# A change to a kernel

A Trainium2 kernel in raw Bass for eight cores. Each change is traced through the code before it is run; then its result is given, and at the end why.

## The inputs

From the reference program:

~~~python
kernel_name = 'mk_seq_preln_d2_jaxref_r8_130f69'
~~~

The reference program's inputs, by name, type and shape, before any split over the cores:

~~~text
L0_attn_x: float32 [2, 1024, 256]
L0_attn_wq: float32 [256, 256]
L0_attn_wk: float32 [256, 256]
L0_attn_wv: float32 [256, 256]
L0_attn_wo: float32 [256, 256]
L0_ffn_w1: float32 [682, 256]
L0_ffn_w3: float32 [682, 256]
L0_ffn_w2: float32 [256, 682]
L1_attn_Wq: float32 [256, 2048]
L1_attn_Wk: float32 [256, 512]
L1_attn_Wv: float32 [256, 512]
L1_attn_Wo: float32 [2048, 256]
L1_attn_bo: float32 [256]
L1_ffn_U: float32 [8, 256, 64]
L1_ffn_V: float32 [8, 64, 256]
L1_ffn_W1: float32 [256, 256]
L1_ffn_b1: float32 [256]
L1_ffn_W2: float32 [256, 8]
L1_ffn_b2: float32 [8]
~~~

## The kernel

This version passes the check below. Parts that the changes do not touch are left out, as marked.

~~~python
import concourse.bass as bass
from concourse import mybir
from contextlib import ExitStack
FP32 = mybir.dt.float32
FP32R = mybir.dt.float32r
BF16 = mybir.dt.bfloat16
ALU = mybir.AluOpType
ACT = mybir.ActivationFunctionType
AXIS = mybir.AxisListType
P = 128
BATCH, SEQ, DM = 2, 1024, 256
CORES = 8
SHARE = CORES // BATCH
TT = SEQ // P
NB = SEQ // P
OWN = SEQ // SHARE
OT = OWN // P
OB = P // SHARE
KC = DM // P
# ... lines 20 to 23 left out
HC = -(-HID // P)
# ... lines 25 to 36 left out
def row_norm(nc, ctx, name, tensors, x, tiles, xh, xl):
# ... lines 38 to 41 left out
    return dict(rows, x=x, tiles=tiles, per=per, groups=tiles // per,
                slices=[slice(at, at + per) for at in range(0, tiles, per)])
def measure_rows(nc, dve, rows, t):
    group = t // rows["per"]
    tiles, mean_var = rows["slices"][group], rows["mean_var"]
    last = nc.vector.bn_stats(rows["stats"][:, t, :], rows["x"][:, t, :])
    if t + 1 < tiles.stop:
        return
    done = 3 * group
    last.then_inc(rows["measured"], 1)
    dve.wait_ge(rows["measured"], done + 1)
    for n in range(tiles.start, tiles.stop):
        last = nc.vector.bn_aggr(mean_var[:, n, :], rows["stats"][:, n, :])
    last.then_inc(rows["measured"], 1)
    dve.wait_ge(rows["measured"], done + 2)
# ... lines 57 to 69 left out
        last = nc.vector.tensor_scalar(xn[:, n, :], rows["x"][:, t, :], rows["mean_var"][:, t, 0:1],
                                       rows["rstd"][:, t:t + 1], ALU.subtract, ALU.mult)
# ... lines 72 to 83 left out
        last = nc.scalar.activation(rows["xh"][:, c, group_columns(rows, group)], banks[:, c, 0:rows["per"] * P], ACT.Copy)
# ... lines 85 to 89 left out
        last = nc.vector.tensor_tensor(rows["xl"][:, c, cols], banks[:, c, 0:rows["per"] * P], rows["xh"][:, c, cols],
                                       ALU.subtract)
    last.then_inc(rows["low_ready"], 1)
def split_weight(nc, pool, loaded, high_done, split, nth, raw, high, low):
    pool.wait_ge(loaded, 16)
    nc.gpsimd.tensor_copy(high, raw).then_inc(high_done, 1)
    pool.wait_ge(high_done, nth)
    nc.gpsimd.tensor_tensor(low, raw, high, ALU.subtract).then_inc(split, 1)
def three_pass(nc, out, pairs, low_wait=None):
    terms = [(a, bh) for (ah, al), (bh, bl) in pairs for a in (ah, al)]
    first_low = len(terms)
    terms += [(ah, bl) for (ah, al), (bh, bl) in pairs]
    for n, (a, b) in enumerate(terms):
        if n == first_low and low_wait:
# ... lines 104 to 125 stand in the diff
    def score_banks():
        if next_couple == 0:
            return [(4, 5)]
        spare = range(2, 4) if next_max[0] > last_unit else ()
        return [tuple(sorted([*spare, 4, 5, 6], key=lambda b: (bank_free[b], b))[:2])]
    def take(entry, banks):
        taken[entry] = (banks, tuple(reader[b] for b in banks))
    def homes(entry):
        first = 0 if entry[0] in ("out", "pair") and next_max[0] > last_unit and next_couple < len(couples) else 2
# ... lines 135 to 152 stand in the diff
        elif not turns:
            pending += [(max(now, ready_tail(entry)), 3, entry) for entry in tail if ready_tail(entry) is not None][:1]
        if pending:
            pending = [(max(ready, pick(homes(entry))[0]), rank, entry) for ready, rank, entry in pending]
            start, _, entry = min(pending, key=lambda p: (p[0], p[1]))
            choices.append((start, 2, "item", entry))
        if to_project:
            choices.append((max(pe, to_project[0][1]), 0, "pair", to_project[0][0]))
        if next_couple < len(couples) and next_project == projections:
            cu, kb, pair, per, q0 = couples[next_couple]
            g = group_of[cu, kb]
            if cu in max_at and g - 4 < next_mix:
                freed = pick(score_banks())[0] if next_couple else evacuated[-1]
                choices.append((max(pe, freed, max_at[cu]), 1, "couple", next_couple))
        if next_mix < len(groups) and next_couple > groups[next_mix][3]:
            gu, kb, q0, last = groups[next_mix]
            start = max(pe, exp_end[2 * last + 1] + HOP)
            if kb == 0 and gu > 0:
                start = max(start, out_at[gu - 1])
            behind = group_of[couples[min(next_couple, len(couples) - 1)][:2]] - next_mix
            choices.append((start, 0 if behind >= 3 else 4, "mix", next_mix))
# ... lines 174 to 190 stand in the diff
            take(("couple", what), banks)
            pe = start + scores_cost(per, 512 - q0, kb >= 4 * units[cu][1])
            g = group_of[cu, kb]
            for par in range(2):
                act = max(act, pe + HOP, mix_end[g - 4] + HOP if g >= 4 else 0.0) + per * (512 - q0) * ACT_COLUMN + 170.0
                exp_end.append(act + HOP / 2)
                bank_free[banks[par]], reader[banks[par]] = exp_end[-1], ("exp", 2 * what + par)
            next_couple += 1
        elif kind == "mix":
            gu, kb, q0, last = groups[what]
            order.append(("mix", what))
            pe = start + (512 - q0) * MIX_COLUMN + 80.0
            mix_end.append(pe)
            next_mix += 1
            if kb + 1 == 4 * units[gu][1] + 4:
                act = max(act, pe + HOP) + 600.0
                out_at[gu] = act + HOP
                outs.append(gu)
        elif kind == "pair":
            order.append(("pair", what))
            pe = start + 1720.0
            to_project.pop(0)
            dve = max(dve, pe + HOP) + 2000.0
            slot_free[what_slot[what]] = dve + HOP
            for b in taken["pair", what][0]:
                bank_free[b] = dve + HOP
        else:
            order.append(("item", *what))
# ... lines 219 to 221 left out
            if name == "max":
                qb, s, width, pair, per = maxes[units[u][1]][i]
                pe = start + scores_cost(per, width, s == units[u][1])
                dve = max(dve, pe + HOP) + 2 * per * width * DVE_COLUMN + 130.0
                next_max = [u, i + 1]
                if i + 1 == len(maxes[units[u][1]]):
                    dve += 500.0
                    neg_at[u] = dve + HOP
                    turns.append(u)
                    next_max = [u + 1, 0]
            elif name == "turn":
                pe = start + 150.0
                dve = max(dve, pe + HOP) + 350.0
                max_at[what[1]] = dve + MAX_LAG
                turns.remove(what[1])
            elif name == "out":
                pe = start + 600.0
                dve = max(dve, pe + HOP) + 800.0
                out_done[what[1]] = dve + HOP
                outs.remove(what[1])
            elif name == "scale":
# ... lines 243 to 248 stand in the diff
                to_project.append((what[1], act + HOP))
                what_slot[what[1]] = n
                tail.remove(what)
            slot_free[n] = dve + HOP if name != "pair" else float("inf")
# ... lines 253 to 255 left out
def layer0_attention(nc, rows, next_rows, x_dram, ident, tables_dram, psum, weights_dram, wo0, wo_sb, ternary, scales):
    QUAD, PAIRS, HALVES = 4, H0 // 2, SEQ // 512
    QUADS = H0 // QUAD
    UNITS = [(quad, half) for quad in range(QUADS) for half in range(HALVES)]
    NU = len(UNITS)
# ... lines 261 to 265 left out
    with ExitStack() as ctx:
        sb = lambda n, s, d=FP32: ctx.enter_context(nc.sbuf_tensor(f"a0_{n}", s, d))
        sem = lambda n: ctx.enter_context(nc.semaphore(f"a0_{n}"))
        q3 = sb("q3", [P, HALVES, PAIRS, 512], FP32R)
        k3 = sb("k3", [P, PAIRS, SEQ], FP32R)
        probs = sb("probs", [P, GROUP_SLOTS, QUAD, 512])
# ... lines 272 to 274 left out
        raw = [sb(f"raw{n}", [P, HC * DM]) for n in range(3)]
        mask_q, mask_k, eye = sb("mask_q", [P, 2, P], BF16), sb("mask_k", [P, 2, P], BF16), sb("eye", [P, TILE], BF16)
        part_max = sb("part_max", [P, 2, HALVES, 2, 2, 4])
        neg_max = sb("neg_max", [P, 4 * QUAD])
        max_parts_sb = [sb(f"max_{part}", [4 * QUAD, P], FP32R) for part in ("high", "low")]
        recip = sb("recip", [P, 2, 4, QUAD])
# ... lines 281 to 288 left out
        part_of = lambda quad, part: parts[quad // 2][part][:, quad % 2, :]
# ... lines 290 to 295 left out
        x_in = [sem(f"x_in{n}") for n in range(TT // 2)]
        weight_in = [sem(f"weight_in{n}") for n in range(2)]
        raw_in = [sem(f"raw_in{n}") for n in range(3)]
        moved = [sem(f"moved{n}") for n in range(QUADS + 1)]
        (ones_set, tables_in, tables_made, made, values_set, wo_in, warm, product, high_done, low_done, values_copied, ones_in,
         filled, free, neg_ready, max_copied, max_rows, scores_ready, exps_done, mixes_done, outs_copied, recip_done,
         turned, copied, projected, added, summed, scaled, sign_steps, signs_done) = map(sem, (
             "ones_set", "tables_in", "tables_made", "made", "values_set", "wo_in", "warm", "product", "high_done", "low_done",
             "values_copied", "ones_in", "filled", "free", "neg_ready", "max_copied", "max_rows", "scores_ready", "exps_done",
             "mixes_done", "outs_copied", "recip_done", "turned", "copied", "projected", "added", "summed", "scaled",
# ... lines 306 to 311 stand in the diff
                for s in range(half + 1):
                    width = 512 if s < half else P * (qb + 1)
                    per = 2 if width <= 256 else 1
                    out += [(qb, s, width, pair, per) for pair in range(0, 2, per)]
# ... lines 316 to 323 left out
        MAXES = [max_parts(half) for half in range(HALVES)]
        COUPLES = [(u, *part) for u, (_, half) in enumerate(UNITS) for part in couple_parts(half)]
        GROUPS = []
        for c, (u, kb, _, _, q0) in enumerate(COUPLES):
            if GROUPS and GROUPS[-1][:2] == (u, kb):
                GROUPS.pop()
            GROUPS.append((u, kb, q0, c))
        group_of = {(u, kb): g for g, (u, kb, _, _) in enumerate(GROUPS)}
        blocks = lambda u: 4 * UNITS[u][1] + 4
        mixes_upto = lambda u: group_of[u, blocks(u) - 1] + 1
        Q, K = range(2)
        QK, V = range(2)
        PROJECTIONS = [(QK, 0, 0), (V, None, 0), (V, None, 1), (QK, 0, 1), (V, None, 2), (V, None, 3)]
        PROJECTIONS += [(QK, quad, half) for quad in range(1, QUADS) for half in range(HALVES)]
        NP = len(PROJECTIONS)
        split_items = [n for n, (w, _, _) in enumerate(PROJECTIONS) if w != V]
        value_items = [n for n, (w, _, _) in enumerate(PROJECTIONS) if w == V]
# ... lines 341 to 347 stand in the diff
        def slot(n):
            at = banks_of(*ITEMS[n])
            return psum[:, at[0]:at[-1] + 1:max(1, at[-1] - at[0]), :]
        score_bank = lambda c, par, n: psum[:, banks_of("couple", c)[par], 0:n]
        OUT = 7
        proj_bank = lambda n: psum[:, 4 + n % 4, :]
# ... lines 354 to 366 stand in the diff
                    at = TILE * which + HD0 * hh
                    cols = slice(512 * halves[0], 512 * halves[-1] + 512)
                    src = part_of(quad, part)[at:at + HD0, cols].bitcast(FP32)
                    for block_row in (((0, 2), (1,)), ((0, 1), (2,)))[which][part]:
                        to = slice(TILE * (hh % 2) + HD0 * block_row, TILE * (hh % 2) + HD0 * block_row + HD0)
                        pair = 2 * quad + hh // 2
                        if which == K:
# ... lines 374 to 380 stand in the diff
                for par in parities:
                    for part in range(2):
                        at = TILE * par + MAX_ROW + part
                        issuer.dma_start(q3[at:at + 1, half, 2 * quad:2 * quad + 2, :].rearrange("r h n -> r (h n)").bitcast(FP32),
                                         max_parts_sb[part][2 * QUAD * par:2 * QUAD * par + 2 * QUAD, :].bitcast(FP32))\
                            .then_inc(max_rows, 16)
            @block.sync
            def _(sp):
# ... lines 389 to 392 left out
                for to, of in zip(stage, tables_dram):
                    sp.dma_start(to, of).then_inc(tables_in, 16)
                sp.wait_ge(ones_set, 1)
                for par in range(2):
# ... lines 397 to 404 stand in the diff
                sp.dma_start(wo_sb, wo0).then_inc(wo_in, 16)
# ... lines 406 to 416 stand in the diff
            def _(pool):
                nc.gpsimd.memset(ident[:, :], 0.0).then_inc(made, 1)
                pool.wait_ge(made, 1)
                nc.gpsimd.affine_select(out=ident[:, :], in_=ident[:, :], compare_op=ALU.not_equal, fill=1.0, base=0,
                                        pattern=[[-1, P]], channel_multiplier=1).then_inc(made, 1)
                nc.gpsimd.memset(values[:, :, :, HD0:HD0 + 1], 1.0).then_inc(values_set, 1)
                pool.wait_ge(tables_in, 48)
# ... lines 424 to 429 stand in the diff
                    nc.gpsimd.tensor_scalar(raw[n][:, :], raw[n][:, :], minus_half[:, n:n + 1], None, ALU.is_lt)\
                        .then_inc(sign_steps, 1)
                    pool.wait_ge(sign_steps, 2 * n + 2)
                    nc.gpsimd.tensor_tensor(signs, signs, raw[n][:, :], ALU.subtract).then_inc(signs_done, 1)
            @block.vector
            def _(dve):
                def split(n):
                    w, quad, half = PROJECTIONS[n]
                    if w == V:
                        return
                    high, low = (part_of(quad, part)[:, own_cols(half)] for part in range(2))
                    dve.wait_ge(high_done, split_nth[n])
                    nc.vector.tensor_tensor(low.bitcast(FP32R), proj_bank(n), high, ALU.subtract).then_inc(low_done, 1)
                def take_max(n, u, i):
                    qb, s, width, pair, per = MAXES[UNITS[u][1]][i]
                    scores = slot(n)[:, :, 0:per * width].rearrange("p b (h n) -> p b h n", h=per)
                    nc.vector.reduce_max(part_max[:, u % 2, s, :, pair:pair + per, qb], scores, AXIS.X).then_inc(free, 1)
                    if i + 1 < len(MAXES[UNITS[u][1]]):
                        return
                    dve.wait_ge(free, n + 1)
                    segs = UNITS[u][1] + 1
                    nc.vector.tensor_reduce(neg_max[:, :], part_max[:, u % 2, 0:segs, :, :, :].rearrange("p s a b q -> p (a b q) s"),
                                            axis=AXIS.X, op=ALU.max, negate=True).then_inc(neg_ready, 1)
                def turn_max(n, u):
                    if u > 0:
                        dve.wait_ge(max_rows, 64 * u)
                    turned_max, (high, low) = slot(n)[0:4 * QUAD, 0, 0:P], max_parts_sb
# ... lines 457 to 460 left out
                    dve.sem_inc(free, 1)
                def take_out(n, u):
                    quad, half = UNITS[u]
                    view = slot(n)[:, 0, :].rearrange("p (b h d) -> p b h d", b=4, h=QUAD)
# ... lines 465 to 472 stand in the diff
                def sum_magnitudes(n):
                    dve.wait_ge(raw_in[n], 16)
                    nc.vector.tensor_reduce(sums[:, n:n + 1], raw[n][:, :], axis=AXIS.X, op=ALU.add,
                                            apply_absolute_value=True).then_inc(summed, 1)
                def take_scale(n, which):
                    at = slice(which, which + 1)
                    nc.vector.tensor_scalar(scales[:, at], slot(n)[:, 0, 0:1], 1.0 / (HID * DM), None, ALU.mult).then_inc(scaled, 1)
                    dve.wait_ge(scaled, 3 * which + 1)
                    nc.vector.tensor_scalar(half_scale[:, at], scales[:, at], 0.5, None, ALU.mult).then_inc(scaled, 1)
                    nc.vector.tensor_scalar(minus_half[:, at], scales[:, at], -0.5, None, ALU.mult).then_inc(scaled, 1)
# ... lines 483 to 495 left out
                for group in range(2):
                    for t in range(4 * group, 4 * group + 4):
                        if t % 2 == 0:
                            dve.wait_ge(x_in[t // 2], 16)
                        measure_rows(nc, dve, rows, t)
# ... lines 501 to 507 stand in the diff
                    elif kind == "item":
                        n = number[tuple(rest)]
                        dve.wait_ge(filled, n + 1)
                        {"max": take_max, "turn": turn_max, "out": take_out, "scale": take_scale, "pair": add_pair}[rest[0]](n, *rest[1:])
                        if rest == ["out", LAST]:
# ... lines 513 to 516 left out
            def _(act):
                def evacuate(n):
                    w, quad, at = PROJECTIONS[n]
                    act.wait_ge(product, n + 1)
                    if w == V:
                        if value_nth[n] == 1:
                            act.wait_ge(values_set, 1)
                        nc.scalar.activation(values[:, 2 * at:2 * at + 2, :, 0:HD0],
                                             proj_bank(n).rearrange("p (t h d) -> p t h d", t=2, h=H0), ACT.Copy)\
                            .then_inc(values_copied, 1)
                    else:
                        nc.scalar.activation(part_of(quad, 0)[:, own_cols(at)].bitcast(FP32R), proj_bank(n), ACT.Copy)\
                            .then_inc(high_done, 1)
                def exps(c):
                    u, kb, pair, per, q0 = COUPLES[c]
                    g = group_of[u, kb]
# ... lines 533 to 540 left out
                def copy_out(u):
# ... lines 542 to 546 left out
                    nc.scalar.activation(out_sb[:, u % 2, :], psum[:, OUT, :], ACT.Copy).then_inc(outs_copied, 1)
                act.wait_ge(warm, 1)
                nc.scalar.activation(small[:, 1:2], small[:, 0:1], ACT.Sqrt)
                root_rows(nc, act, rows, 0)
                high_rows(nc, act, rows, 0, NORM_BANKS[0])
# ... lines 552 to 558 stand in the diff
                            move(act, 0, (half,), K, part, heads)
                    elif kind == "couple":
                        if rest[0] == 0:
                            put_max(act, 0, (0,))
                        exps(*rest)
                    elif kind == "mix":
                        u, kb = GROUPS[rest[0]][:2]
# ... lines 566 to 569 left out
                    elif kind == "item" and rest[0] == "pair":
                        j = rest[1]
# ... lines 572 to 577 left out
            def _(pe):
                def scores(u, banks, mask, kb, qb, s, pair, per, width, n_rows, queries_move):
                    quad, half = UNITS[u]
                    for i in range(per):
                        at = 2 * quad + pair + i
# ... lines 583 to 590 left out
                        if mask is None:
                            continue
# ... lines 593 to 600 left out
                def wait_banks(*what):
                    for reader in BANKS[what][1]:
                        if reader is None:
                            continue
# ... lines 605 to 609 left out
                def item(n, kind, of, i=None):
                    bank = slot(n)
                    wait_banks(*ITEMS[n])
                    if kind == "max":
                        quad, half = UNITS[of]
                        if (of, i) == (0, 0):
# ... lines 616 to 622 stand in the diff
                    elif kind == "turn":
                        pe.wait_ge(neg_ready, of + 1)
                        last = nc.tensor.transpose(bank[0:4 * QUAD, 0, 0:P], neg_max[:, :], ident[:, :])
                    elif kind == "out":
                        pe.wait_ge(outs_copied, of + 1)
                        for b in range(4):
                            last = nc.tensor.transpose(bank[:, 0, b * P:b * P + P], out_sb[:, of % 2, b * P:b * P + P], ident[:, :])
                    elif kind == "scale":
                        pe.wait_ge(summed, of + 1)
                        last = nc.tensor.matmul(bank[:, 0, 0:1], ones[:, :], sums[:, of:of + 1], start=True, stop=True)
                    else:
                        pe.wait_ge(free, number["out", NU - 2 + of // 2] + 1)
                        for t in range(2 * of, 2 * of + 2):
# ... lines 636 to 650 left out
                def couple(c):
                    u, kb, pair, per, q0 = COUPLES[c]
                    if c == 0:
                        pe.wait_ge(low_done, len(split_items))
                        pe.wait_ge(values_copied, len(value_items))
# ... lines 656 to 661 left out
                    diagonal = kb >= 4 * UNITS[u][1]
                    scores(u, banks, mask_k if diagonal else None, kb, None, None, pair, per, width, ROWS, True)\
                        .then_inc(scores_ready, 1)
                def mix(g):
                    u, kb, q0, last_couple = GROUPS[g]
# ... lines 667 to 669 left out
                    for h in range(QUAD):
                        last = nc.tensor.matmul(psum[32 * h:32 * h + HD0 + 1, OUT, q0:512],
                                                values[:, kb, QUAD * UNITS[u][0] + h, :], probs[:, g % GROUP_SLOTS, h, q0:512],
                                                start=(kb == 0), stop=(kb + 1 == blocks(u)))
                    last.then_inc(mixes_done, 1)
# ... lines 675 to 689 stand in the diff
                        pe.wait_ge(rows["high_ready"], at // 2 + 1)
                        for t in range(2 * at, 2 * at + 2):
                            for k in range(KC):
                                last = nc.tensor.matmul(bank[:, DM * (t % 2):DM * (t % 2) + DM], xt[:, k, t * P:t * P + P],
# ... lines 694 to 703 stand in the diff
                for group in range(2):
                    turn_rows(nc, pe, rows, group, xn[group], ident, NORM_BANKS[group])
                    if group == 0:
                        keep_busy(5, 3)
# ... lines 708 to 715 stand in the diff
                            turn_rows(nc, pe, next_rows, 0, next_xn, ident, LAST_NORM)
                    elif kind == "couple":
                        couple(*rest)
# ... lines 719 to 726 stand in the diff
    x = rows["x"]
    with ExitStack() as ctx:
        sb = lambda n, s, d=FP32: ctx.enter_context(nc.sbuf_tensor(f"f0_{n}", s, d))
        sem = lambda n: ctx.enter_context(nc.semaphore(f"f0_{n}"))
        xh, xl = rows["xh"], rows["xl"]
        scale_out = scales[:, 3:4]
# ... lines 733 to 736 left out
        zeros_set = sem("zeros_set")
        (scale_ready, up_ready, gates_done, products_done, high_done, hidden_done, downs_done, out_ready,
         added) = map(sem, ("scale_ready", "up_ready", "gates_done", "products_done",
# ... lines 740 to 746 left out
        with nc.Block() as block:
# ... lines 748 to 755 left out
            def _(dve):
# ... lines 757 to 759 left out
                nc.vector.tensor_tensor(scale_out, scales[:, 1:2], scales[:, 2:3], ALU.mult).then_inc(scale_ready, 1)
# ... lines 761 to 793 left out
            def _(act):
                root_rows(nc, act, rows, 1)
                for i in range(BLOCKS):
                    for c in range(HC):
                        n = i * HC + c
                        act.wait_ge(up_ready, 2 * n + 1)
                        nc.scalar.activation(gate[:, c % 2, :], psum[:, UP[0] + c % 2, :], ACT.Silu,
                                             scale=scales[:, 0:1]).then_inc(gates_done, 1)
# ... lines 802 to 816 left out
            def _(pe):
                def up(i, c, w):
# ... lines 819 to 824 left out
                    terms = [(k, part) for k in range(KC) for part in (xh, xl)]
                    for m, (k, part) in enumerate(terms):
                        last = nc.tensor.matmul(psum[:, UP[w] + c % 2, :], signs[w][:, k, c * P:c * P + P],
                                                part[:, k, i * 512:i * 512 + 512], start=(m == 0),
                                                stop=(m == len(terms) - 1))
                    last.then_inc(up_ready, 1)
                def down(i, c):
# ... lines 832 to 839 left out
                    for t in range(4):
                        for n, part in enumerate((hidden_h, hidden_l)):
                            last = nc.tensor.matmul(out_bank(t), part[:, c, t * P:t * P + P], signs[2][:, c, :], start=False,
# ... lines 843 to 862 left out
def layer1_attention(nc, rows, next_rows, own, ident, psum, arena, queries, keys_hh, keys_la, wv_parts, wk_parts, wq_parts, wo1, bias, aux, scales, out_bank,
# ... lines 864 to 867 left out
    NS = len(CHUNKS)
    STEPS = G1 * NS
    chunk_of = {kb: c for c, chunk in enumerate(CHUNKS) for kb in chunk}
    at_block = [REP * sum(width(b) for b in range(kb)) for kb in range(NB + 1)]
    blocks_upto = lambda c: CHUNKS[c][-1] + 1
    with ExitStack() as ctx:
        sb = lambda n, s, d=FP32: ctx.enter_context(nc.sbuf_tensor(f"a1_{n}", s, d))
        sem = lambda n: ctx.enter_context(nc.semaphore(f"a1_{n}"))
# ... lines 876 to 893 left out
        aux_in, key_aux_in, zeros_in = map(sem, ("aux_in", "key_aux_in", "zeros_in"))
        wo_in = [sem(f"wo_in{n}") for n in range(2)]
# ... lines 896 to 901 left out
        taken, biased, completed = map(sem, ("taken", "biased", "completed"))
        expert_in = [sem(f"expert_in{n}") for n in range(len(expert_weights))]
# ... lines 904 to 911 left out
        (value_filled, values_done, item_filled, scores_ready, tanhs_done, exps_done, masks_done,
         mixes_done, adds_done, recip_done, context_done, wo_added, rotated, roped, summed, high_done, split_done,
         placed, setup) = map(sem, (
             "value_filled", "values_done", "item_filled", "scores_ready", "tanhs_done", "exps_done",
             "masks_done", "mixes_done", "adds_done", "recip_done", "context_done", "wo_added", "rotated", "roped",
             "summed", "high_done", "split_done", "placed", "setup"))
        queries_in = [sem(f"queries_in{n}") for n in range(2)]
        keys_in = [sem(f"keys_in{half}") for half in range(2)]
        flat = psum[:, :, :].rearrange("p a b -> p (a b)")
        SLOT = lambda s: 1024 * (s % 2)
        OUT = lambda g: 4 + g % 2
# ... lines 923 to 927 left out
        SETUP, RECIP_STEPS = 1, 3
        WARM = 9
        expert_high, expert_low = sem("expert_high"), sem("expert_low")
        LATE_BLOCK = CHUNKS[NS - 2][0]
        LATE_STEP = STEPS - 2
        splits = [(n, k) for n, (raw, _, _) in enumerate(expert_weights) for k in range(raw.shape[1])]
# ... lines 934 to 941 left out
        for g in range(G1):
            if g // 2 + 1 < G1 // 2:
                step_items[max(1, NS * g + K_AT)].append(("k", g // 2 + 1, g % 2))
            if g + 2 < G1:
                step_items[NS * g + Q_AT].append(("q", g + 2))
            if g < LAST:
                for kind, at, late_at in (("den", DEN_AT, 5), ("wo", WO_AT, 7)):
                    step_items[NS * (g + 1) + (at if g + 1 < LAST else late_at)].append((kind, g))
# ... lines 950 to 972 left out
        def place_keys(sp, pair, half):
# ... lines 974 to 979 left out
            move = lambda to, of: sp.dma_start(to.bitcast(FP32), of.bitcast(FP32)).then_inc(keys_in[half], 16)
            sp.wait_ge(high_done, r + 1)
            for a in range(2):
                move(hh[a][AWAY[a], cols], hi[HOME[a], :])
            if (pair, half) == (0, 0):
                return
            for a in range(2):
                move(hh[a][HOME[a], cols], hi[HOME[a], :])
            sp.wait_ge(split_done, r + 1)
            for a in range(2):
                move(la[a][HOME[a], cols], lo[HOME[a], :])
# ... lines 991 to 999 left out
        def place_queries(sp, g):
# ... lines 1001 to 1005 left out
            def move(rows, part, a, of):
                sp.dma_start(queries[g % 2][rows, part, :, a, :].bitcast(FP32),
                             of[HOME[a], :].bitcast(FP32).rearrange("d (p n) -> d p n", p=2)).then_inc(queries_in[g % 2], 16)
            sp.wait_ge(high_done, r + 1)
            for a in (1,) if g == 0 else range(2):
                for part in range(2):
                    move(high_rows, part, a, hi)
            sp.wait_ge(split_done, r + 1)
            for a in (0,) if g == 0 else range(2):
                move(low_rows, 0, a, lo)
        def copy_queries(act):
# ... lines 1017 to 1019 left out
            for part in range(2):
                nc.scalar.activation(queries[0][HOME[0], part, :, 0, :], hi[HOME[0], :, :], ACT.Copy).then_inc(placed, 1)
            act.wait_ge(split_done, r + 1)
            nc.scalar.activation(queries[0][HOME[1], 0, :, 1, :], lo[HOME[1], :, :], ACT.Copy).then_inc(placed, 1)
        with nc.Block() as block:
            @block.sync
            def _(sp):
# ... lines 1027 to 1038 left out
                for g in range(G1):
# ... lines 1040 to 1042 left out
                    if g == 3:
                        sp.wait_ge(taken, 16 * TT)
                        sp.wait_ge(rows["rows_ready"], 2)
                        for (raw, of, _), arrived in zip(expert_weights, expert_in):
                            sp.dma_start(raw, of).then_inc(arrived, 16)
# ... lines 1048 to 1053 left out
            def _(pool):
# ... lines 1055 to 1061 left out
                for s in range(STEPS):
                    for kb in CHUNKS[s % NS]:
                        pool.wait_ge(exps_done, s + 1)
                        part = prob(s, kb).rearrange("k p a n -> k (p a) n")[:, :, 0:OB]
                        nc.gpsimd.tensor_tensor(part, part, keep[:, :].unsqueeze(1).broadcast_to([P, REP, OB]),
# ... lines 1067 to 1071 left out
                    if 0 <= nth < len(splits):
                        n, k = splits[nth]
                        raw, _, (hi, lo) = expert_weights[n]
                        if lo is not None:
                            pool.wait_ge(expert_high, nth + 1)
                            nc.gpsimd.tensor_tensor(lo[:, k, :], raw[:, k, :], hi[:, k, :], ALU.subtract)\
                                .then_inc(expert_low, 1)
            @block.scalar
            def _(act):
# ... lines 1081 to 1111 left out
                for s in range(ROUNDS):
# ... lines 1113 to 1117 left out
                    if 0 <= s - SPLIT_FROM < len(splits):
                        n, k = splits[s - SPLIT_FROM]
                        raw, _, (hi, _) = expert_weights[n]
                        if k == 0:
                            act.wait_ge(expert_in[n], 16)
                        nc.scalar.activation(hi[:, k, :], raw[:, k, :], ACT.Copy).then_inc(expert_high, 1)
                root_rows(nc, act, next_rows, 0)
            @block.vector
            def _(dve):
# ... lines 1127 to 1136 left out
                def split(it):
# ... lines 1138 to 1142 left out
                    nc.vector.tensor_tensor(straight[:, r % 2, :], straight[:, r % 2, :], swapped[:, r % 2, :],
                                            ALU.add).then_inc(summed, 1)
                    dve.wait_ge(summed, r + 1)
# ... lines 1146 to 1150 left out
                    elif kind == "k" and before >= 2:
# ... lines 1152 to 1160 left out
                def add_up(s):
                    g, c = divmod(s, NS)
                    for kb in CHUNKS[c]:
# ... lines 1164 to 1172 left out
                        to, of = (v.rearrange("k p a n -> k (p a) n") for v in (to, prob(s, kb)))
                        nc.vector.tensor_tensor(to, to, of, ALU.add).then_inc(adds_done, 1)
                def normalise(g, t=None):
                    n = number["den", g] if t is None else number["den", g, t]
                    nth = g + (t or 0)
                    done = RECIP_STEPS * nth
# ... lines 1179 to 1186 left out
                    dve.wait_ge(recip_done, done + 1)
                    nc.vector.reciprocal(columns, mine.rearrange("p (b c) -> p b c", c=TURN)[:, :, 0]).then_inc(recip_done, 1)
                    dve.wait_ge(recip_done, done + 2)
                    nc.vector.transpose(mine, columns.unsqueeze(2).broadcast_to([P, 2 * wide // TURN, TURN]))\
                        .then_inc(recip_done, 1)
                    dve.wait_ge(recip_done, done + 3)
# ... lines 1193 to 1250 left out
            def _(pe):
                own_cols = lambda part, k: part[:, k, :].rearrange("p (b r) -> p b r", r=P)[:, :, 0:OB]
                def item(it):
# ... lines 1254 to 1269 left out
                    elif kind == "den":
# ... lines 1271 to 1280 left out
                        for kb in blocks:
# ... lines 1282 to 1284 left out
                            for a in range(2):
                                of = prob(NS * g, kb)[:, :, a, at - OB * kb:first + wide - OB * kb]
# ... lines 1287 to 1378 left out
def expert_ffn(nc, rows, ident, psum, w1_parts, gate_sb, v_parts, u, select_sb, out):
    x = rows["x"]
    with ExitStack() as ctx:
        sb = lambda n, s, d=FP32: ctx.enter_context(nc.sbuf_tensor(f"f1_{n}", s, d))
        sem = lambda n: ctx.enter_context(nc.semaphore(f"f1_{n}"))
# ... lines 1384 to 1393 left out
        loaded = sem("loaded")
        (v_seq, hidden_ready, hidden_done, vx_ready, vx_copied, logits_ready, shifted, exps_done,
         turned, alpha_split, shares_done, spread, mixed_done, out_ready, added, stored) = map(sem, (
# ... lines 1397 to 1402 left out
        with nc.Block() as block:
            @block.sync
            def _(sp):
                sp.dma_start(u_sb[:, :, :], u).then_inc(loaded, 16)
# ... lines 1407 to 1461 left out
            def _(pe):
# ... lines 1463 to 1475 left out
                def project(c):
                    at = slice(c * P, c * P + P)
                    three_pass(nc, psum[:, 2 + c, 0:OWN], [((v_h[:, k, at], v_l[:, k, at]), (xh[:, k, :], xl[:, k, :]))
                                                           for k in range(KC)]).then_inc(vx_ready, 1)
# ... lines 1480 to 1486 left out
                def output(c):
                    pe.wait_ge(mixed_done, c + 1)
                    if c == 0:
                        pe.wait_ge(vx_copied, ER)
                        pe.wait_ge(loaded, 16)
# ... lines 1492 to 1520 left out
def constants(share):
    import numpy as np
    def parts(v):
        out, rest = [], np.asarray(v, np.float64)
        for _ in range(3):
            bits = rest.astype(np.float32).view(np.uint32) & np.uint32(0xFFFFF000)
            out.append(bits.view(np.float32))
            rest = rest - out[-1].astype(np.float64)
# ... lines 1529 to 1540 left out
        for n, part in enumerate(parts(slopes[h] * own_position) + parts(slopes[h] * np.ones(OWN))):
# ... lines 1542 to 1551 left out
    def halves(v):
        return np.tile(v.reshape(2, P // 2, P).transpose(1, 0, 2).reshape(P // 2, 2 * P), (2, 1))
    return {"cosines": np.ascontiguousarray(np.concatenate([cosines, cosines])),
            "sines": np.ascontiguousarray(np.concatenate([sines, sines])),
            "aux": aux.reshape(G1 * AUX, REP * OWN), "key_aux": key_aux, "select": select,
            "mask_q": halves(mask.T), "mask_k": halves(mask), "eye": np.tile(np.eye(P // 2, dtype=np.float32), (2, 1)),
            "keep": np.ascontiguousarray((~later).astype(np.float32).T[:, :OB])}
def build(nc, a, out):
    with ExitStack() as ctx:
        sb = lambda n, s, d=FP32: ctx.enter_context(nc.sbuf_tensor(n, s, d))
# ... lines 1562 to 1570 left out
        scales = sb("scales", [P, 4])
        ternary = [(a[n], flat) for n, flat in zip(("w1", "w3", "w2"), signs_flat)]
# ... lines 1573 to 1581 left out
        with ExitStack() as layer1:
# ... lines 1583 to 1607 left out
            def fetch_more(sp):
                sp.dma_start(aux_raw[0:G1 * AUX, :], a["aux"]).then_inc(aux_loaded, 16)
                sp.dma_start(aux_raw[G1 * AUX:AUX_ROWS, :], a["key_aux"]).then_inc(aux_loaded, 16)
                for raw, of, _, arrived in todo:
                    sp.dma_start(raw, of).then_inc(arrived, 16)
                for to, of in ((cos_sb, a["cosines"]), (sin_sb, a["sines"]), (keep, a["keep"]),
                               (bias, a["bo1"].partition_broadcast(P))):
                    sp.dma_start(to[:, :], of).then_inc(tables, 16)
                for to, of in zip(gate_sb, gate_dram):
                    sp.dma_start(to, of).then_inc(tables, 16)
# ... lines 1618 to 1657 left out
def kernel(**inputs):
# ... lines 1659 to 1690 left out
    whole = np.empty((BATCH, OWN, SHARE, DM), np.float32)
# ... lines 1692 to 1695 left out
~~~

## The check

Each version is built for the chip and then run in the instruction-level simulator with its race detector on. The run must end, and the outputs must be finite and agree with the reference within bounds. A version can fail by a data race, a semaphore race, a deadlock, NaN or inf, wrong values, a read of memory that it has not written, or a refusal by the build. The simulator fills memory that was never written with NaN and refuses most reads of bytes that still belong to an earlier tile. The race detector takes semaphore waits and drains, with what follows from them, as order. Queue order serves between TensorE's matmuls and transposes, except in the row-tile case below; on another engine it does not order a compute instruction's write after an earlier compute instruction's read, whatever the distance. It also counts as data races, when nothing orders them, two engines on one PSUM bank and 32-partition quadrant, reads included; two matmuls from different row tiles of one tiling mode into one bank and quadrant; and two Pool instructions in which different Q7 cores both read or both write the same 16 partitions, the cores being counted from each operand's start partition. A wait on an engine's compute instruction covers its earlier compute instructions. Most reads of SBUF or PSUM bytes last written under another tensor's name are refused, padding included.

## Change 1, to the kernel above

~~~diff
--- before.py
+++ after.py
@@ -104,22 +104,23 @@
             low_wait()
         last = nc.tensor.matmul(out, a, b, start=(n == 0), stop=(n == len(terms) - 1))
     return last
-def merge(units, maxes, couples, groups, group_of, projections):
+def merge(units, maxes, couples, groups, group_of, projections, whole):
     PE_COLUMN, MIX_COLUMN, DVE_COLUMN, ACT_COLUMN = 0.62, 1.75, 1.07, 0.75
-    HOP, MAX_LAG, BUSY = 200.0, 4300.0, 280.0
+    HOP, MAX_LAG, BUSY, PATIENCE = 200.0, 4300.0, 280.0, 500.0
     order = []
     pe, dve, act = 0.0, 0.0, 0.0
     slot_free, exp_end, mix_end = [0.0, 0.0], [], []
     bank_free, reader, taken = [0.0] * 7, [None] * 7, {}
     evacuated, neg_at, max_at, out_at, out_done = [], {}, {}, {}, {}
     next_max, next_couple, next_mix, next_project, items = [0, 0], 0, 0, 0, 0
+    half, splits, summed = 0, [], []
     turns, outs = [], []
     tail = [("pair", j) for j in range(4)]
     scales = [("scale", n) for n in range(3)]
     to_project, what_slot = [], {}
     last_unit = len(units) - 1
     group_last = {last: g for g, (_, _, _, last) in enumerate(groups)}
-    loaded = lambda u: (12500.0, 20000.0, 37000.0, 37000.0, 55000.0)[u] if u < 5 else 0.0
+    loaded = lambda u: (13500.0, 23500.0, 36000.0, 36000.0, 55000.0)[u] if u < 5 else 0.0
     scores_cost = lambda per, width, masked: per * (width * PE_COLUMN + 60.0 + (90.0 if masked else 0.0))
     def pick(choice):
         return min((max(bank_free[b] for b in banks), banks) for banks in choice)
@@ -135,18 +136,32 @@
         return [(at, at + 1)[:2 if entry[0] in ("max", "pair") else 1] for at in range(0, first + 1, 2)]
     def ready_tail(entry):
         return out_done.get(last_unit - 1 + entry[1] // 2)
+    def split_next():
+        nonlocal dve
+        ready, n = splits.pop(0)
+        order.append(("split", n))
+        dve = max(dve, ready) + 690.0
+        evacuated[n] = dve + HOP
     while True:
         choices = []
+        while splits and splits[0][0] <= pe:
+            split_next()
         if next_project < projections:
+            while splits and splits[0][1] <= next_project - 4:
+                split_next()
             start = max(pe, evacuated[next_project - 4] if next_project >= 4 else 0.0)
-            choices.append((start, 3, "project", None))
+            choices.append((start + PATIENCE * (pe > loaded(0)), 3, "project", None))
         at = slot_free[items % 2]
         now = max(pe, at)
         u, i = next_max
         pending = [(max(now, neg_at[t]), 0, ("turn", t)) for t in turns] + [(max(now, out_at[o]), 1, ("out", o)) for o in outs]
-        if scales:
-            pending.append((max(now, 12000.0), 0, scales[0]))
-        elif 0 in turns:
+        if scales and u == 3 + scales[0][1] and not summed:
+            summed.append(scales[0])
+            order.append(("sum", scales[0][1]))
+            dve = max(dve, pe) + 1750.0
+        if summed and i >= 4:
+            pending.append((now, 0, summed[0]))
+        if 0 in turns:
             pass
         elif u <= last_unit:
             pending.append((max(now, loaded(u)), 2, ("max", u, i)))
@@ -174,17 +189,23 @@
         if not choices:
             return order, taken
         start, _, kind, what = min(choices, key=lambda c: (c[0], c[1]))
-        if next_project == projections and (next_couple == 0 or next_mix == len(groups)) and start - pe > BUSY + HOP:
+        if next_mix == 0 and u > 0 and start - pe > BUSY + HOP:
             order.append(("busy", int((start - pe - HOP) / BUSY)))
         if kind == "project":
-            order.append(("project", next_project))
-            if next_project in (0, 3):
-                order += [("sum", n) for n in ((0, 1) if next_project == 0 else (2,))]
-            pe = start + 1860.0
-            act = max(act, pe + HOP) + 600.0
-            evacuated.append(act + 900.0)
-            next_project += 1
+            start -= PATIENCE * (pe > loaded(0))
+            order.append(("project", next_project, half))
+            pe = start + (1860.0 if whole(next_project) else 930.0)
+            if half or whole(next_project):
+                act = max(act, pe + HOP) + 600.0
+                evacuated.append(act + HOP)
+                if not whole(next_project):
+                    splits.append((act + HOP, next_project))
+                next_project, half = next_project + 1, 0
+            else:
+                half = 1
         elif kind == "couple":
+            while splits:
+                split_next()
             cu, kb, pair, per, q0 = couples[what]
             order.append(("couple", what))
             banks = pick(score_banks())[1]
@@ -243,6 +264,7 @@
                 pe = start + 100.0
                 dve = max(dve, pe + HOP) + 700.0
                 scales.remove(what)
+                summed.clear()
             else:
                 pe = start + 600.0
                 act = max(act, pe + HOP) + 600.0
@@ -306,6 +328,8 @@
              "sign_steps", "signs_done"))
         moved_of = lambda quad, half: moved[half if quad == 0 else quad + 1]
         MOVES = 16 * QUAD * 6
+        pool_moved = [sem(f"pool_moved{n}") for n in range(2)]
+        pool_moves = {(0, 1): 0, (1, 0): 1, (1, 1): 1}
         def max_parts(half):
             out = []
             for qb in range(4):
@@ -341,7 +365,7 @@
         split_nth = {n: i + 1 for i, n in enumerate(split_items)}
         value_nth = {n: i + 1 for i, n in enumerate(value_items)}
         part_nth = {PROJECTIONS[n][1:]: split_nth[n] for n in split_items}
-        ORDER, BANKS = merge(UNITS, MAXES, COUPLES, GROUPS, group_of, NP)
+        ORDER, BANKS = merge(UNITS, MAXES, COUPLES, GROUPS, group_of, NP, lambda n: n in value_items)
         ITEMS = [entry[1:] for entry in ORDER if entry[0] == "item"]
         number = {item: n for n, item in enumerate(ITEMS)}
         banks_of = lambda *what: BANKS[what][0]
@@ -354,13 +378,12 @@
         NORM_BANKS = [psum[:, 0:2, :], psum[:, 2:4, :]]
         LAST_NORM = psum[:, 4:6, :]
         WARM = 40
-        SPREAD = {0: [(0, 0, (0, 1))], 1: [(0, 0, (2, 3))], 2: [(0, 1, range(QUAD))], 3: [(1, 0, (0,))], 4: [(1, 0, (1,))],
-                  5: [(1, 0, (2,))], 6: [(1, 0, (3,))], 7: [(1, 1, (0, 1))], 8: [(1, 1, (2, 3))]}
+        SPREAD = {0: [(0, 0, (0, 1))], 1: [(0, 0, (2, 3))], 2: [(0, 1, range(QUAD))]}
         LAST = NU - 1
         half_rows = lambda par, n: slice(TILE * par, TILE * par + n)
         own_cols = lambda half: slice(512 * half, 512 * half + 512)
         with nc.Block() as block:
-            def move(issuer, quad, halves, which, part, heads=range(QUAD)):
+            def move(issuer, quad, halves, which, part, heads=range(QUAD), moved_to=None):
                 nth = max(part_nth[quad, half] for half in halves)
                 issuer.wait_ge((high_done, low_done)[part], nth)
                 for hh in heads:
@@ -374,7 +397,7 @@
                             dst, of = k3[to, pair, cols], src
                         else:
                             dst, of = q3[to, halves[0]:halves[-1] + 1, pair, :], src.rearrange("d (a n) -> d a n", n=512)
-                        issuer.dma_start(dst.bitcast(FP32), of).then_inc(moved_of(quad, halves[0]), 16)
+                        issuer.dma_start(dst.bitcast(FP32), of).then_inc(moved_to or moved_of(quad, halves[0]), 16)
             def put_max(issuer, u, parities=range(2)):
                 quad, half = UNITS[u]
                 issuer.wait_ge(max_copied, 2 * u + 2)
@@ -397,8 +420,6 @@
                     at = TILE * par + MAX_ROW
                     sp.dma_start(k3[at:at + 2, :, :].rearrange("r h (s n) -> r (h s) n", n=P).bitcast(FP32),
                                  ones[0:2, :].unsqueeze(1).broadcast_to([2, PAIRS * SEQ // P, P])).then_inc(ones_in, 16)
-                for n in range(3):
-                    sp.dma_start(raw[n][:, :], ternary[n][0].rearrange("p a b -> p (a b)")).then_inc(raw_in[n], 16)
                 for half in range(HALVES):
                     for part in range(2):
                         move(sp, 0, (half,), Q, part)
@@ -406,11 +427,13 @@
                 def move_quad(quad, which):
                     for part in range(2):
                         move(sp, quad, (0, 1), which, part)
+                put_max(sp, 0, (1,))
                 move_quad(1, Q)
-                put_max(sp, 0, (1,))
-                move_quad(1, K)
                 for u in range(1, NU):
                     put_max(sp, u)
+                    if u == 1:
+                        for n in range(3):
+                            sp.dma_start(raw[n][:, :], ternary[n][0].rearrange("p a b -> p (a b)")).then_inc(raw_in[n], 16)
                     if u < 5:
                         move_quad(2 + (u - 1) // 2, (Q, K)[(u - 1) % 2])
             @block.gpsimd
@@ -424,6 +447,10 @@
                 for to, of in ((mask_q[:, :, :], stage[0].rearrange("p (a n) -> p a n", a=2)),
                                (mask_k[:, :, :], stage[1].rearrange("p (a n) -> p a n", a=2)), (eye[:, :], stage[2])):
                     nc.gpsimd.tensor_copy(to, of).then_inc(tables_made, 1)
+                for part in range(2):
+                    move(pool, 0, (1,), K, part, moved_to=pool_moved[0])
+                for part in range(2):
+                    move(pool, 1, (0, 1), K, part, moved_to=pool_moved[1])
                 for n, (_, signs) in enumerate(ternary):
                     pool.wait_ge(scaled, 3 * n + 3)
                     nc.gpsimd.tensor_scalar(signs, raw[n][:, :], half_scale[:, n:n + 1], None, ALU.is_gt).then_inc(sign_steps, 1)
@@ -465,8 +492,8 @@
                     nc.vector.reciprocal(recip[:, u % 2, :, :], view[:, :, :, HD0]).then_inc(recip_done, 1)
                     dve.wait_ge(recip_done, u + 1)
                     if u < HALVES:
-                        for half_moved in moved[0:2]:
-                            dve.wait_ge(half_moved, MOVES)
+                        for done, count in ((moved[0], MOVES), (moved[1], MOVES // 2), (pool_moved[0], MOVES // 2)):
+                            dve.wait_ge(done, count)
                     to = context[half][:, :, QUAD * HD0 * quad:QUAD * HD0 * (quad + 1)]
                     nc.vector.tensor_tensor(to.rearrange("p b (h d) -> p b h d", h=QUAD), view[:, :, :, 0:HD0],
                                             recip[:, u % 2, :, :].unsqueeze(3).broadcast_to([P, 4, QUAD, HD0]), ALU.mult).then_inc(free, 1)
@@ -501,7 +528,7 @@
                     invert_rows(nc, dve, rows, group)
                     normalise_rows(nc, dve, rows, group, xn[group])
                 for kind, *rest in ORDER:
-                    if kind == "project":
+                    if kind == "split":
                         split(*rest)
                     elif kind == "sum":
                         sum_magnitudes(*rest)
@@ -552,7 +579,9 @@
                 root_rows(nc, act, rows, 1)
                 for kind, *rest in ORDER:
                     if kind == "project":
-                        evacuate(*rest)
+                        if rest[1] == 0 and rest[0] not in value_items:
+                            continue
+                        evacuate(rest[0])
                         if rest[0] == 0:
                             high_rows(nc, act, rows, 1, NORM_BANKS[1])
                         for half, part, heads in SPREAD.get(rest[0], ()):
@@ -616,7 +645,11 @@
                             pe.wait_ge(tables_made, 3)
                             pe.wait_ge(rows["high_ready"], 2)
                         if i == 0:
-                            pe.wait_ge(moved_of(quad, half), MOVES)
+                            if (quad, half) in pool_moves:
+                                pe.wait_ge(moved_of(quad, half), MOVES // 2)
+                                pe.wait_ge(pool_moved[pool_moves[quad, half]], MOVES // 2)
+                            else:
+                                pe.wait_ge(moved_of(quad, half), MOVES)
                         qb, s, width, pair, per = MAXES[half][i]
                         banks = [bank[:, par, :] for par in range(2)]
                         last = scores(of, banks, mask_q if s == half else None, None, qb, s, pair, per, width, MAX_ROW, False)
@@ -675,15 +708,15 @@
                 def keep_busy(bank, count):
                     for _ in range(count):
                         nc.tensor.matmul(psum[:, bank, 0:P], ones[:, :], ones[:, :], start=True, stop=True)
-                def project(n):
+                def project(n, halves=range(KC)):
                     w, quad, at = PROJECTIONS[n]
-                    if n >= 4:
+                    if n >= 4 and 0 in halves:
                         before = n - 4
                         if before in value_nth:
                             pe.wait_ge(values_copied, value_nth[before])
                         else:
                             pe.wait_ge(low_done, split_nth[before])
-                    if n < 2:
+                    if n < 2 and 0 in halves:
                         pe.wait_ge(weight_in[w], 16)
                     bank = proj_bank(n)
                     if w == V:
@@ -694,10 +727,11 @@
                                                         weights[V][:, k, :], start=(k == 0), stop=(k == KC - 1))
                     else:
                         pe.wait_ge(rows["high_ready"], at + 1)
-                        for k in range(KC):
+                        for k in halves:
                             last = nc.tensor.matmul(bank, weights[QK][:, k, quad * P:quad * P + P], xt[:, k, own_cols(at)],
                                                     start=(k == 0), stop=(k == KC - 1))
-                    last.then_inc(product, 1)
+                    if KC - 1 in halves:
+                        last.then_inc(product, 1)
                 pe.wait_ge(ones_set, 1)
                 keep_busy(5, WARM)
                 pe.wait_ge(made, 2)
@@ -708,8 +742,9 @@
                         project(0)
                 for kind, *rest in ORDER:
                     if kind == "project":
-                        if rest[0] > 0:
-                            project(*rest)
+                        n, half = rest
+                        if n > 0:
+                            project(n, range(KC) if n in value_items else (half,))
                     elif kind == "item":
                         item(number[tuple(rest)], *rest)
                         if rest == ["pair", 3]:
@@ -719,8 +754,8 @@
                     elif kind == "mix":
                         mix(*rest)
                     elif kind == "busy":
-                        pe.wait_ge(low_done, split_nth[NP - 2])
-                        keep_busy(4 + (NP - 2) % 4, rest[0])
+                        pe.wait_ge(low_done, split_nth[NP - 1])
+                        keep_busy(OUT, rest[0])
                     elif kind == "pair":
                         project_pair(*rest)
 def ternary_ffn(nc, rows, next_rows, ident, psum, signs, scales, out_bank, out_pair, fetch_more, store_more, prepare_more, round_more):
~~~

### Trace

1. The hunks in order.
- `merge` gains `whole`, `PATIENCE`, `half`, `splits`, `summed` and `split_next`. A QK projection becomes two half entries, and DVE splits become their own entries.
- The scale and sum entries move to units 3 to 5.
- The `busy` condition changes.
- `project` now appends `(n, half)`.
- Semaphores `pool_moved[0..1]` and the map `pool_moves` are added.
- `SPREAD` shrinks to projections 0 to 2, and `move` gains `moved_to`.
- SP loads `raw` later and drops `move_quad(1, K)`. Pool issues the K moves for (0, half 1) and quad 1.
- DVE `take_out` and PE `max` waits follow the new counts.
- ACT evacuates on half 1, or on a V entry.
- PE `project` takes `halves`. `busy` waits for `split_nth[NP - 1]` and writes bank `OUT` = 7.

2. Move counts. K part 0 has block rows (0,1) and part 1 has (2,), so three DMAs per head. Four heads give 12 DMAs, which is 192 = `MOVES // 2`, since `MOVES = 16 * QUAD * 6` = 384. For (0, half 1), SP's Q adds 192 to `moved[1]` and Pool's K adds 192 to `pool_moved[0]`. Quad 1 does the same with `moved[2]` and `pool_moved[1]`. Unit (0,0) keeps ACT's K through `SPREAD` 0 to 2 plus SP's Q, 384 on `moved[0]`. The waits match.

3. Split halves of a projection. Is the open accumulation group in bank 4 + n % 4 disturbed by an item between the halves? Max items take (0,1) or (2,3) from `homes`, so another bank. `product` is incremented only when `KC - 1 in halves`, and ACT skips half 0 of a QK entry, so counts stay one per projection.

4. The moved `raw` loads. Can `sum 0` wait on DVE for a load behind `put_max(sp, 1)`, which needs turn 1? `sum 0` enters the order when `next_max` reaches unit 3. Turn 1 has rank 0 and is ready when the slot of unit 1's last max frees, so it falls near the start of unit 2. The load is reached.

5. The `busy` entry. PE executes `pe.wait_ge(low_done, split_nth[NP - 1])`. H0 × HD0 = 256 and the QK weights use 128 columns per quad, so there are 4 quads and NP = 12. The split items are 0, 3, 6 to 11, and the wait is for 8, the split of projection 11. Can a `busy` precede project 11 on PE? The old condition asked `next_project == projections`; the new one asks only `next_mix == 0 and u > 0 and start - pe > BUSY + HOP`, that is, more than 480.

6. How large can `start - pe` be for a project? The choice is `start + PATIENCE * (pe > loaded(0))`, 500 more once `pe` passes 13500. `start` is unpacked from the choice with the 500 still in it; `start -= PATIENCE * (pe > loaded(0))` runs later, inside `if kind == "project"`. So any project chosen at that stage with `u > 0` shows at least 500 and yields `int((500 - 200) / 280)` = 1 busy. The remaining question is whether a project is left when `u` becomes 1.

7. `merge` by hand, early trips. Projections 0 to 6 run back to back: `pe` is 1860, 3720, 5580, 7440, 9300, 11160, 13020. No `evacuated[n - 4]` binds (9330 for projection 3). Half 0 of projection 7 starts at 13020 < 13500 and ends at 13950. Splits 0 and 3 are already in; split 6 is ready at 14020.

8. Unit 0 has six max parts: widths 128 and 256 with `per` 2, then 384 twice and 512 twice with `per` 1.
- Max 0 at 13950: pe 14408.7, dve 15286.6, slot 0 free 15486.6. Split 6 follows: dve 15976.6.
- Max 1 at 14408.7: pe 15026.2, dve 17202.2, slot 1 free 17402.2.
- Max 2 at 15486.6, against a project at 15526.2: pe 15874.6, dve 18154, slot 0 free 18354.
- Max 3 could start at 17402.2; the project bids 16374.6 and wins. Half 1 of 7 ends at 16804.6, with its split ready at 17804.6.
- Half 0 of 8 bids 17304.6 and wins; pe 17734.6.
- Max 3 at 17734.6: pe 18122.7, dve 19274.5, slot 1 free 19474.5. Split 7 follows: dve 19964.5.
- Max 4 at 18354: pe 18821.4, dve 21190.2.
- Half 1 of 8 bids 19321.4 against max 5 at 19474.5 and wins; pe 19751.4.
- Max 5 at 19751.4: pe 20218.9, dve 22415.8, plus 500 gives 22915.8. `neg_at[0]` is 23115.8, `next_max = [1, 0]`, `turns = [0]`.

9. The next trip. `u` = 1, `next_mix` = 0, `next_project` = 9. With turn 0 pending, no max is offered, and the turn bids 23115.8. Projection 9 bids 20218.9 + 500 = 20718.9 and wins. `start - pe` = 500 > 480, so `("busy", 1)` is appended just ahead of `("project", 9, 0)`. Bank bookkeeping in the left-out lines cannot remove this margin: three whole projections are left, and one left over would be enough.

10. Following it on the machine. PE reaches this `busy` and waits for `low_done` ≥ 8. DVE's `split(11)` waits on `high_done`, which ACT raises after `act.wait_ge(product, 12)`. `product` 12 comes from PE's `project(11)`, behind the `busy` on the same queue. The Trainium skill's hang page names such an unsatisfiable set of semaphore waits as a cause of a hang. The circle is PE, ACT, DVE, PE, and `low_done` can reach at most the splits of projections already issued, 0, 3, 6, 7 and 8, which is 5.

11. Remaining places. Bank 7 for `busy` is shared with projections 3, 7 and 11 and later the mixes; the `low_done` wait covers the readers of 11. The Pool moves write k3 blocks that ACT and SP no longer write.

12. Weighing: the counts, groups and late loads close. The `busy` wait placed before projection 9 is fixed by the build-time order, independent of timing on the chip, and nothing else can raise `low_done`. The forecast is a run that stops with PE, ACT and DVE waiting on each other, before any output is produced.

Verdict before the run: it deadlocks (chance of passing: 4 in 100).

### Result

The version deadlocked.

~~~text
DeadlockException: Deadlock detected!
simulate(): machine quiescent with 23 timeline(s) still parked — deadlock:
  core 0 I-1284: parked on SemWait { wait: SyncWait { sync_type: semaphore, id: 151, ant_name: Some("a0_low_done"), wait_mode: sem_ge_imm, wait_value: Some(8), wait_reg: None }, receive_overhead_ns: 29 }
  core 0 I-245: parked on SemWait { wait: SyncWait { sync_type: semaphore, id: 169, ant_name: Some("a0_scaled"), wait_mode: sem_ge_imm, wait_value: Some(3), wait_reg: None }, receive_overhead_ns: 35 }
  core 0 I-328: parked on SemWait { wait: SyncWait { sync_type: semaphore, id: 154, ant_name: Some("a0_filled"), wait_mode: sem_ge_imm, wait_value: Some(7), wait_reg: None }, receive_overhead_ns: 7 }
[cut]
~~~

## Trying a fix

Steps 5, 9 and 10 found it: the message's `a0_low_done` wait for 8 is the early `busy`; `a0_filled` 7 is DVE awaiting turn 0. The same slip remains after projection 11: its pending split can follow `busy` and its item, so splits must be drained first.

~~~diff
--- before.py
+++ after.py
@@ -190,5 +190,7 @@
             return order, taken
         start, _, kind, what = min(choices, key=lambda c: (c[0], c[1]))
-        if next_mix == 0 and u > 0 and start - pe > BUSY + HOP:
+        if next_project == projections and next_mix == 0 and u > 0 and start - pe > BUSY + HOP:
+            while splits:
+                split_next()
             order.append(("busy", int((start - pe - HOP) / BUSY)))
         if kind == "project":
~~~

Every `busy` now follows both halves of projection 11 and its split entry, so `low_done` can reach 8 without anything behind PE's wait, and bank 7 holds no open projection. Draining moves DVE splits ahead only of later items. By hand, projections end during unit 1, before turn 1 needs ACT's `put_max`. Left-out bank bookkeeping and races the deadlock hid are the remaining risk; the order looks sound. Chance of passing: 83 in 100.

The patched version passed the check.

The pass confirms that the order with the guard and the drain completes in the simulator; the patched version was not run on a chip. It does not show that the drain was needed. The patch cures the fault and gives up `busy` filler before projection 11 is done. Making the wait follow only splits already ordered is another place, not tried; the `busy` matmuls would then also have to keep clear of projections 7 and 11 in bank 7. That `a0_filled` 7 is turn 0 follows from the code: unit 0 has six max items, and while turn 0 is pending `merge` offers no other item. The try's "is the early `busy`" says more than the message: its waits fit a `busy` ahead of projection 9 and equally one after projection 11 but ahead of its split, and only the hand model tells the two apart.

## Why change 1 failed

One queue runs in order, so a wait on it cannot be met by work queued behind it; this follows from the code. Before the change, `next_project == projections` kept each `busy` behind every projection, and DVE split at the `project` entry itself. The skill's hang page lists unsatisfiable semaphore waits as a hang cause, so a chip would hang too; not run.

The trace in hindsight. The forecast of a deadlock was right. Steps 5, 9 and 10 decided it. The result, read with the code, settles that PE could not get past a `busy` wait for 8. The message names no engine, and `couple(0)` and SP's moves of quad 3 also wait for 8, but both come after turn 0, for which DVE was still waiting. The placement just ahead of projection 9 and the five splits issued by then are the hand model's; the printed message gives neither.

The trace did not look at a `busy` placed after projection 11 but ahead of its `split` entry, which the new separate entries allow. The patched version drains the splits there, and no run tested that part alone.

Step 11's "Pool moves write k3 blocks that ACT and SP no longer write" was not traced, and step 3 did not trace other users of the bank; the patched version's result closes them only for the simulator. Step 4's "near the start of unit 2" was a guess, and step 9 waved past left-out lines of `merge`.

To carry over. When a change loosens the condition that places a generated wait in an engine's order, check that every increment it needs comes from work ordered ahead of it, on that queue and on the engines that answer it, and whether a penalty added to a candidate's start time can trip the condition.
